# A change to a kernel

A Trainium2 kernel in raw Bass. Each change is traced through the code before it is run; then its result is given, and at the end why.

## The inputs

The reference program's inputs, by name, type and shape:

~~~text
x: float32 [4, 512, 512]
ctx_512: float32 [4, 512, 128]
L0_xattn_W0: float32 [8, 128, 64]
L0_xattn_a_self0: float32 [8, 64]
L0_xattn_a_neigh0: float32 [8, 64]
L0_xattn_b0: float32 [8, 64]
L0_xattn_W1: float32 [8, 512, 64]
L0_xattn_a_self1: float32 [8, 64]
L0_xattn_a_neigh1: float32 [8, 64]
L0_xattn_b1: float32 [8, 64]
L0_ffn_gate_w: float32 [8, 512]
L0_ffn_gate_proj: float32 [8, 352, 512]
L0_ffn_up_proj: float32 [8, 352, 512]
L0_ffn_down_proj: float32 [8, 512, 352]
L1_xattn_W_k: float32 [128, 128]
L1_xattn_b_k: float32 [128]
L1_xattn_ln_gamma: float32 [512]
L1_xattn_ln_beta: float32 [512]
L1_ffn_w_gate: float32 [512, 2048]
L1_ffn_w_up: float32 [512, 2048]
L1_ffn_w_down: float32 [2048, 512]
~~~

## The kernel

This version passes the check below. Parts that the changes do not touch are left out, as marked.

~~~python
from contextlib import ExitStack
from itertools import islice
import concourse.bass as bass
from concourse import mybir
F32 = mybir.dt.float32
F32R = mybir.dt.float32r
BF16 = mybir.dt.bfloat16
I32 = mybir.dt.int32
ALU = mybir.AluOpType
ACT = mybir.ActivationFunctionType
AX = mybir.AxisListType
P = 128
B, N, D = 4, 512, 512
T = B * N // P
TB = N // P
# ... lines 16 to 22 left out
EPS = 1e-5
# ... lines 24 to 32 left out
def load_expert(sp, rt, dram, e, gate_up=True, down=True):
    at = slice(e, e + 1) if isinstance(e, int) else bass.ds(e, 1)
# ... lines 35 to 40 left out
class Chain:
    def __init__(self, eng, sem):
        self.eng, self.sem, self.n = eng, sem, 0
    def link(self, ins):
        self.n += 1
        ins.then_inc(self.sem, 1)
        self.eng.wait_ge(self.sem, self.n)
def product3(eng, out, lhs_hi, lhs_lo, rhs_hi, rhs_lo, start, stop):
    eng.matmul(out, lhs_hi, rhs_lo, start=start, stop=False)
    eng.matmul(out, lhs_lo, rhs_hi, start=False, stop=False)
    return eng.matmul(out, lhs_hi, rhs_hi, start=False, stop=stop)
class Norm:
    def __init__(self, tag, sb, sem, X, ident, negh, banks, buffers=2):
        self.X, self.ident, self.negh, self.banks, self.nb = X, ident, negh, banks, buffers
        self.stats = sb(tag + "stats", [P, TB, 6], F32)
# ... lines 56 to 61 stand in the diff
        self.xn_ready = sem(tag + "xn_ready")
        self.turned = sem(tag + "turned")
        self.hi_done = sem(tag + "hi_done")
        self.lo_done = sem(tag + "lo_done")
    def dve_stats(self, chain, c):
        for i in range(TB):
            ins = chain.eng.bn_stats(self.stats[:, i, :], self.X[:, TB * c + i, :])
        chain.link(ins)
        for i in range(TB):
            ins = chain.eng.bn_aggr(self.mv[:, TB * c + i, :], self.stats[:, i, :])
        chain.link(ins)
        chain.eng.tensor_scalar(self.ve[:, TB * c:TB * c + TB], self.mv[:, TB * c:TB * c + TB, 1], EPS, None,
                                ALU.add).then_inc(self.var_ready, 1)
    def pool_rstd(self, eng, c):
# ... lines 76 to 81 stand in the diff
        if t >= self.nb:
            eng.wait_ge(self.turned, t - self.nb + 1)
        eng.tensor_scalar(self.xn[:, t % self.nb, :], self.X[:, t, :], self.mv[:, t, 0:1], self.rstd[:, t:t + 1],
                          ALU.subtract, ALU.mult).then_inc(self.xn_ready, 1)
    def pe_turn(self, eng, t):
        k = len(self.banks)
        bank = self.banks[t % k]
        eng.wait_ge(self.xn_ready, t + 1)
        if t >= k:
            eng.wait_ge(self.lo_done, t - k + 1)
        for d in range(DC):
            ins = eng.transpose(bank[:, P * d:P * d + P], self.xn[:, t % self.nb, P * d:P * d + P], self.ident[:, :])
        ins.then_inc(self.turned, 1)
    def act_hi(self, eng, t, hi):
        eng.wait_ge(self.turned, t + 1)
        eng.copy(hi, self.banks[t % len(self.banks)].rearrange("p (d n) -> p d n", d=DC)).then_inc(self.hi_done, 1)
    def dve_lo(self, eng, t, hi, lo):
        eng.wait_ge(self.hi_done, t + 1)
        eng.tensor_tensor(lo, self.banks[t % len(self.banks)].rearrange("p (d n) -> p d n", d=DC), hi.bitcast(F32),
                          ALU.subtract).then_inc(self.lo_done, 1)
def gat_one_hot(nc, outer, dram):
    X, ident, negh, flag = outer["X"], outer["ident"], outer["negh"], outer["flag"]
# ... lines 104 to 110 stand in the diff
        ctx_lo = sb("ctx_lo", [P, T, CTX], F32R)
        w_raw = sb("w_raw", [P, 1 + DC, H * FO])
        w_hi = sb("w_hi", [P, 1 + DC, H * FO], F32R)
        w_lo = sb("w_lo", [P, 1 + DC, H * FO], F32R)
        att = sb("att", [P, 2, H * FO])
        b0_col = sb("b0_col", [P, DC])
        b1_row = sb("b1_row", [P, D])
        stats = sb("stats", [P, TB, 6])
        mv = sb("mean_var", [P, T, 2])
        ve = sb("var_eps", [P, T])
        rstd = sb("rstd", [P, T])
# ... lines 122 to 154 left out
        var_ready, rstd_ready = sem("ga_var_ready"), sem("ga_rstd_ready")
        hot_ready, turned, pick_done = sem("ga_hot_ready"), sem("ga_turned"), sem("ga_pick_done")
# ... lines 157 to 160 left out
        o_done, z_exp, y_ready, x_added = sem("ga_o_done"), sem("ga_z_exp"), sem("ga_y_ready"), sem("ga_x_added")
        dve_chain = sem("ga_dve_chain")
        bounds_ready, bounds_turned = sem("ga_bounds_ready"), sem("ga_bounds_turned")
        pool_const = outer["pool_const"]
        steps = [(b if b < B else None, b - 1 if b >= 1 else None) for b in range(B + 1)]
        with nc.Block() as block:
            @block.sync
            def _(sp):
# ... lines 169 to 177 left out
                load_expert(sp, outer["route"], dram, 0)
# ... lines 179 to 182 left out
            def _(pool):
                pool.memset(ident[:, :], 0.0).then_inc(pool_const, 1)
                pool.memset(negh[:, :], -0.5).then_inc(pool_const, 1)
# ... lines 186 to 188 left out
                def rstd_of(b):
                    pool.wait_ge(var_ready, b + 1)
                    s = slice(TB * b, TB * b + TB)
                    pool.tensor_tensor(rstd[:, s], ve[:, s], negh[:, 0:TB], ALU.pow).then_inc(rstd_ready, 1)
# ... lines 193 to 199 left out
                def add_x(b, i):
                    t = TB * b + i
                    pool.wait_ge(y_ready, t + 1)
                    pool.tensor_tensor(X[:, t, :], X[:, t, :], zbuf[:, t % 2, :], ALU.add).then_inc(x_added, 1)
# ... lines 204 to 216 left out
            def _(pe):
                pe.wait_ge(pool_const, 3)
                def turn_hot(b, i):
# ... lines 220 to 226 left out
                    ins.then_inc(turned, 1)
# ... lines 228 to 288 left out
            def _(act):
# ... lines 290 to 296 left out
                def pick_of(b, i):
                    t = TB * b + i
                    act.wait_ge(turned, t + 1)
# ... lines 300 to 306 left out
                def elu_parts(b, fc):
# ... lines 308 to 311 left out
                    act.activation(ebuf[:, j % 2, :], HBANK[j % 2], ACT.Exp, bias=b0_col[:, fc:fc + 1])
                    act.activation(rbuf[:, j % 2, :], HBANK[j % 2], ACT.Relu, bias=b0_col[:, fc:fc + 1]).then_inc(h_act, 1)
# ... lines 314 to 320 left out
                def z_exp_of(b, n):
                    t = TB * b + n
                    act.wait_ge(ring_free, 2 * TB * b + TB + n + 1)
                    act.activation(zexp[:, t % 2, :], zbuf[:, t % 2, :], ACT.Exp).then_inc(z_exp, 1)
# ... lines 325 to 346 left out
            def _(dve):
                chain = Chain(dve, dve_chain)
                dve.wait_ge(pool_const, 3)
                def norm_stats(b):
                    dve.wait_ge(ld_x[b], 16)
                    for i in range(TB):
                        ins = dve.bn_stats(stats[:, i, :], X[:, TB * b + i, :])
                    chain.link(ins)
                    for i in range(TB):
                        ins = dve.bn_aggr(mv[:, TB * b + i, :], stats[:, i, :])
                    chain.link(ins)
                    dve.tensor_scalar(ve[:, TB * b:TB * b + TB], mv[:, TB * b:TB * b + TB, 1], EPS, None,
                                      ALU.add).then_inc(var_ready, 1)
                def one_hot(t):
                    if t % TB == 0:
                        dve.wait_ge(rstd_ready, t // TB + 1)
                    if t >= 2:
                        dve.wait_ge(turned, t - 1)
                    a = adj[:, t % 2, :]
                    chain.link(dve.tensor_scalar(a, X[:, t, :], mv[:, t, 0:1], rstd[:, t:t + 1], ALU.subtract,
                                                 ALU.mult))
# ... lines 368 to 376 left out
                def bound_part(layer):
# ... lines 378 to 381 left out
                    for k in ([0] if layer == 0 else range(1, 1 + DC)):
                        ins = dve.tensor_tensor(w_raw[:, k, :], w_raw[:, k, :], att[:, 0, :], ALU.mult)
                    chain.link(ins)
                    s = slice(0, 1) if layer == 0 else slice(1, 1 + DC)
# ... lines 386 to 410 left out
                def z_of(b, n):
                    t = TB * b + n
                    dve.wait_ge(o_done, t + 1)
                    if t >= 2:
                        dve.wait_ge(x_added, t - 1)
                    dve.tensor_tensor(zbuf[:, t % 2, :], RING[(2 * TB * b + TB + n) % 3], b1_row[:, :],
                                      ALU.add).then_inc(ring_free, 1)
                def elu_z(b, n):
# ... lines 419 to 421 left out
                    dve.scalar_tensor_tensor(out=zbuf[:, k, :], in0=zbuf[:, k, :], scalar=0.0,
                                             in1=zexp[:, k, :], op0=ALU.max, op1=ALU.add).then_inc(y_ready, 1)
# ... lines 424 to 452 left out
                chain.link(dve.tensor_scalar(tops[:, :, :], top[:, :, 0:2], MASK, None, ALU.mult))
# ... lines 454 to 460 left out
                chain.link(dve.tensor_tensor(hw[:, :], hcol[:, :], wmax[:, 1:1 + DC], ALU.mult))
# ... lines 462 to 464 left out
                dve.tensor_reduce(red[:, 0:1], row[0:1, 0:P], AX.X, ALU.min)
                dve.tensor_reduce(red[:, 1:2], row[0:1, P:2 * P], AX.X, ALU.max)
                dve.tensor_reduce(red[:, 2:3], row[0:1, 2 * P:3 * P], AX.X, ALU.max)
                chain.link(dve.tensor_reduce(red[:, 3:4], row[0:1, 3 * P:4 * P], AX.X, ALU.add))
                chain.link(dve.tensor_tensor(red[:, 4:5], red[:, 1:2], red[:, 2:3], ALU.mult))
                chain.link(dve.tensor_scalar(red[:, 5:7], red[:, 3:5], BOUND_MAX, None, ALU.is_le))
# ... lines 471 to 476 stand in the diff
    def link(self, ins):
        self.n += 1
        ins.then_inc(self.sem, 1)
        self.eng.wait_ge(self.sem, self.per * self.turn + self.n)
    def end(self):
        assert self.n == self.per, self.n
def gat_general(nc, outer, dram):
    X, ident, negh, ps = (outer[k] for k in ("X", "ident", "negh", "ps"))
    with ExitStack() as ctx:
        def sb(name, shape, dt=F32):
            return ctx.enter_context(nc.sbuf_tensor("gg_" + name, shape, dt))
        sems = []
        def sem(name):
            sems.append(nc.alloc_semaphore(name="gg_" + name))
            return sems[-1]
# ... lines 492 to 495 left out
        bias = sb("bias", [P, 2, D])
# ... lines 497 to 505 left out
        mv = sb("mv", [P, T, 2])
        st = sb("st", [P, 6])
        rstd = sb("rstd", [P, T])
# ... lines 509 to 512 left out
        nmax = sb("nmax", [P, 1])
        den = sb("den", [P, 1])
# ... lines 515 to 517 left out
        head_const, var_ready, rstd_ready, chain0 = sem("head_const"), sem("var_ready"), sem("rstd_ready"), sem("chain0")
        L = [{k: sem(f"{k}{layer}") for k in
              ("lhs_ready", "feat_done", "neigh_ready", "neigh_turned", "nT_ready", "spread", "spread_read",
               "sc_ready", "al_ready", "al_turned", "alT_ready", "mixed", "z_ready", "ez_ready", "y_ready", "y_turned",
               "chain_f", "chain_h", "chain_m", "chain_z", "mask_ready")} for layer in range(2)]
        with nc.Block() as block:
            @block.sync
            def _(sp):
# ... lines 526 to 529 left out
                for layer in range(2):
# ... lines 531 to 533 left out
                    sp.dma_start(bias[:, layer, :], dram[f"b{layer}"].broadcast_to([P, D])).then_inc(ld, 16)
            @block.gpsimd
            def _(pool):
# ... lines 537 to 540 left out
                pool.wait_ge(var_ready, 1)
                for c in range(B):
                    s = slice(TB * c, TB * c + TB)
                    pool.tensor_tensor(rstd[:, s], rstd[:, s], negh[:, 0:TB], ALU.pow).then_inc(rstd_ready, 1)
            @block.tensor
            def _(pe):
                pe.wait_ge(ld, 16 * 8)
                pe.wait_ge(head_const, 2)
                for layer in range(2):
# ... lines 550 to 559 left out
                    with pe.Fori(0, B) as b:
# ... lines 561 to 563 left out
                        with pe.Fori(0, TB) as i:
# ... lines 565 to 576 left out
                            if layer == 0:
                                pe.wait_ge(q["y_ready"], b * TB + i + 1)
# ... lines 579 to 582 left out
            def _(act):
                for layer in range(2):
                    q = L[layer]
                    with act.Fori(0, T) as t:
                        with act.Fori(0, H) as h:
                            n = t * H + h
                            act.wait_ge(q["sc_ready"], n + 1)
                            act.activation(al[:, :], sc[:, :], ACT.Exp, bias=nmax[:, 0:1],
                                           accum_out=den[:, 0:1]).then_inc(q["al_ready"], 1)
                        act.wait_ge(q["z_ready"], t + 1)
                        act.activation(ez[:, :], ez[:, :], ACT.Exp).then_inc(q["ez_ready"], 1)
            @block.vector
            def _(dve):
# ... lines 596 to 598 left out
                for t in range(T):
                    chain.link(dve.bn_stats(st[:, :], X[:, t, :]))
                    chain.link(dve.bn_aggr(mv[:, t, :], st[:, :]))
                dve.tensor_scalar(rstd[:, :], mv[:, :, 1], EPS, None, ALU.add).then_inc(var_ready, 1)
                dve.wait_ge(rstd_ready, B)
                for layer in range(2):
                    q = L[layer]
                    src, chunks = (cT, 1) if layer == 0 else (hT, DC)
                    with dve.Fori(0, T) as t:
# ... lines 608 to 611 left out
                        lc.link(dve.tensor_tensor(tmp[:, :], ps[:, 0, :], att[:, layer, 0, :], ALU.mult))
                        lc.link(dve.tensor_reduce(s_self[:, bass.ds(t, 1), :], tmp[:, :].rearrange("p (h o) -> p h o", h=H),
                                                  AX.X, ALU.add))
                        lc.link(dve.tensor_tensor(tmp[:, :], ps[:, 0, :], att[:, layer, 1, :], ALU.mult))
# ... lines 616 to 621 left out
                    with dve.Fori(0, B) as b:
# ... lines 623 to 627 left out
                        with dve.Fori(0, TB) as i:
# ... lines 629 to 631 left out
                            lc.link(dve.tensor_scalar(mask[:, :], X[:, bass.ds(t, 1), :], mv[:, bass.ds(t, 1), 0],
                                                      rstd[:, bass.ds(t, 1)], ALU.subtract, ALU.mult))
                            lc.link(dve.tensor_scalar(mask[:, :], mask[:, :], -1.0, None, ALU.add))
                            dve.tensor_scalar(mask[:, :], mask[:, :], MASK, None, ALU.mult).then_inc(q["mask_ready"], 1)
                            lc.end()
                            with dve.Fori(0, H) as h:
# ... lines 638 to 642 left out
                                lc.link(dve.scalar_tensor_tensor(out=sc[:, :], in0=sc[:, :], scalar=SLOPE, in1=sc[:, :],
                                                                 op0=ALU.mult, op1=ALU.max))
                                lc.link(dve.tensor_tensor(sc[:, :], sc[:, :], mask[:, :], ALU.add))
                                dve.tensor_reduce(nmax[:, 0:1], sc[:, :], AX.X, ALU.max,
# ... lines 647 to 650 left out
                                lc.link(dve.reciprocal(den[:, :], den[:, :]))
                                dve.wait_ge(q["mixed"], n + 1)
                                lc.link(dve.tensor_scalar(z[:, bass.ds(h * FO, FO)], ps[:, 4, 0:FO], den[:, 0:1], None,
                                                          ALU.mult))
                                lc.link(dve.tensor_copy(tmp[:, 0:1], den[:, 0:1]))
                                lc.end()
                            lc = LoopChain(dve, q["chain_z"], 3 if layer == 0 else 4, t)
                            lc.link(dve.tensor_tensor(z[:, :], z[:, :], bias[:, layer, :], ALU.add))
# ... lines 659 to 661 left out
                            if layer == 0:
                                dve.scalar_tensor_tensor(out=z[:, :], in0=z[:, :], scalar=0.0, in1=ez[:, :],
                                                         op0=ALU.max, op1=ALU.add).then_inc(q["y_ready"], 1)
# ... lines 665 to 672 left out
        nc.clear_and_free_semaphores(sems)
        nc.all_engine_barrier()
class Units:
    def __init__(self, tag, outer, U, R, slots, w_hi, w_lo, x_hi, x_lo, hid_hi, hid_lo, los):
        ps = outer["ps"]
        self.U, self.R, self.slots, self.los = U, R, slots, los
        self.w_hi, self.w_lo, self.x_hi, self.x_lo, self.hid_hi, self.hid_lo = w_hi, w_lo, x_hi, x_lo, hid_hi, hid_lo
        self.raw_gu, self.raw_dn, self.ld_gu, self.ld_dn = (outer[k] for k in ("raw_gu", "raw_dn", "ld_gu", "ld_dn"))
# ... lines 681 to 683 left out
        sem = outer["sem"]
# ... lines 685 to 694 left out
    def load_gate_up(self, sp, src, u, r):
        sp.wait_ge(self.gate_up_lo, self.R * u + (r - self.slots + 1))
        sp.dma_start(self.raw_gu[:, r % self.slots, :, :],
                     src[bass.ds(self.R * u + r, 1)].rearrange("o p k n -> (o p) k n")
                     ).then_inc(self.ld_gu[r % self.slots], 16)
# ... lines 700 to 703 left out
    def act_gate_up(self, act, u, r, first=False):
        uses = self.R // self.slots
        act.wait_ge(self.ld_gu[r % self.slots], 16 * uses * u + 16 * (r // self.slots + 1))
        if not first:
            act.wait_ge(self.products, self.at(u - 1, 3, r) + 1)
        act.copy(self.w_hi[:, r, 0:2, :], self.raw_gu[:, r % self.slots, :, :]).then_inc(self.gate_up_hi, 1)
# ... lines 710 to 714 left out
    def pool_gate_up(self, pool, u, r):
        pool.wait_ge(self.gate_up_hi, self.R * u + (r + 1))
        pool.tensor_tensor(self.w_lo[:, r, 0:2, :], self.raw_gu[:, r % self.slots, :, :],
# ... lines 718 to 722 left out
    def pe_gate_up(self, pe, u, c, first=False, between=None):
        s = slice(N * c, N * c + N)
        for r in range(self.R):
# ... lines 726 to 729 left out
            for k, bank in ((0, self.GATE), (1, self.UP)):
                for d in range(DC):
                    w = slice(P * d, P * d + P)
                    ins = product3(pe, bank[self.bank(c, r)], self.w_hi[:, r, k, w], self.w_lo[:, r, k, w],
                                   self.x_hi[:, d, s], self.x_lo[:, d, s], d == 0, d == DC - 1)
# ... lines 735 to 738 left out
    def pe_down(self, pe, u, c):
# ... lines 740 to 743 left out
        for i in range(TB):
            pe.wait_ge(self.acc_free, 16 * u + (4 * c + i + 1))
            s = slice(P * i, P * i + P)
# ... lines 747 to 765 left out
    def dve_hid(self, dve, u, c, r, sg, out):
        dve.wait_ge(self.silu, self.at(u, c, r) + 1)
        k = self.bank(c, r)
        dve.tensor_tensor(out, sg[:, k, :], self.UP[k], ALU.mult).then_inc(self.hid_made, 1)
    def dve_wait_acc(self, dve, u, c, i):
        dve.wait_ge(self.acc_done, 16 * u + (4 * c + i + 1))
def route(nc, outer, dram):
    X, ident, negh, ps, sem, rt = (outer[k] for k in ("X", "ident", "negh", "ps", "sem", "route"))
    J = 2 * T
    XN = 4
    with ExitStack() as ctx:
        def sb(name, shape, dt=F32):
            return ctx.enter_context(nc.sbuf_tensor("r_" + name, shape, dt))
        x_hi = sb("x_hi", [P, DC, N], F32R)
        x_lo = sb("x_lo", [P, DC, N], F32R)
# ... lines 781 to 792 left out
        den = sb("den", [P, T])
# ... lines 794 to 817 left out
        norm = Norm("r_", sb, sem, X, ident, negh, [ps[:, 0, :], ps[:, 1, :]], XN)
# ... lines 819 to 825 left out
        with nc.Block() as block:
            @block.sync
            def _(sp):
                sp.dma_start(gw_raw[:, :, :], dram["gate_w"]).then_inc(ld_gw, 16)
                for t in range(T):
                    sp.wait_ge(norm.xn_ready, t + 1)
                    sp.dma_start(rt["xn_dram"][P * t:P * t + P, :], norm.xn[:, t % XN, :]).then_inc(xn_stored[t % XN], 16)
# ... lines 833 to 835 left out
            def _(pool):
# ... lines 837 to 846 left out
                for c in range(B):
                    norm.pool_rstd(pool, c)
# ... lines 849 to 855 left out
            def _(pe):
                for c in range(B):
                    for i in range(TB):
                        norm.pe_turn(pe, TB * c + i)
                    pe.wait_ge(norm.lo_done, TB * (c + 1))
# ... lines 861 to 864 left out
                    for d in range(DC):
                        ins = product3(pe, LG[0:E, :], gw_hi[:, d, :], gw_lo[:, d, :], x_hi[:, d, :], x_lo[:, d, :],
# ... lines 867 to 883 left out
            def _(act):
# ... lines 885 to 899 left out
                act.activation(ex[:, :, :], lg[:, :, :], ACT.Exp).then_inc(exped, 1)
            @block.vector
            def _(dve):
# ... lines 903 to 909 left out
                norm.dve_stats(chain, 0)
                for c in range(B):
                    if c + 1 < B:
                        norm.dve_stats(chain, c + 1)
                    for i in range(TB + 1):
                        t = TB * c + i
                        if i < TB:
                            if t >= XN:
                                dve.wait_ge(xn_stored[t % XN], 16 * (t // XN))
                            norm.dve_norm(dve, t)
                        if i >= 1:
                            norm.dve_lo(dve, t - 1, x_hi[:, :, P * (i - 1):P * i], x_lo[:, :, P * (i - 1):P * i])
# ... lines 922 to 930 left out
                link(dve.tensor_tensor(eq[:, :, :, :], eq[:, :, :, :],
                                       before_e[:, :, :].unsqueeze(1).broadcast_to([P, T, E, E]), ALU.mult))
# ... lines 933 to 937 left out
                link(dve.tensor_tensor(ex[:, :, :], keep[:, :, :], ex[:, :, :], ALU.mult))
                link(dve.tensor_reduce(den[:, :], ex[:, :, :], AX.X, ALU.add))
                link(dve.reciprocal(den[:, :], den[:, :]))
                link(dve.tensor_tensor(tw[:, :, :], ex[:, :, :], per_e(den[:, :]), ALU.mult))
                link(dve.tensor_copy(iota_f[:, :], iota_i[:, :]))
                link(dve.tensor_copy(tok_f[:, :], tok_i[:, :]))
                link(dve.tensor_scalar(steps[:, :], iota_f[:, 0:T], float(P), None, ALU.mult))
# ... lines 945 to 966 left out
                link(dve.tensor_scalar(cumb[:, z, :], start[:, :], float(P), 1.0, ALU.mult, ALU.add))
                link(dve.tensor_tensor(pos[:, :, :], pos[:, :, :], cumb[:, z, :].unsqueeze(1).broadcast_to([P, T, E]),
                                       ALU.add))
                link(dve.tensor_tensor(high[:, :, :], keep[:, :, :], pos[:, :, :], ALU.mult))
                link(dve.tensor_scalar(high[:, :, :], high[:, :, :], -1.0, None, ALU.add))
                link(dve.tensor_scalar(low[:, :, :], keep[:, :, :], -BIG, BIG - 1.0, ALU.mult, ALU.add))
# ... lines 973 to 983 left out
                dve.tensor_tensor(blk_hot[:, :, :].rearrange("p (t k) b -> p t (k b)", k=2),
                                  blk_hot[:, :, :].rearrange("p (t k) b -> p t (k b)", k=2),
                                  tok_f[:, :].unsqueeze(2).broadcast_to([P, T, 2 * REAL]), ALU.mult).then_inc(hot, 1)
                link(dve.tensor_tensor(low[:, :, :], low[:, :, :], per_e(pos2[:, :, 0]), ALU.is_equal))
                link(dve.tensor_tensor(low[:, :, :], low[:, :, :], tw[:, :, :], ALU.mult))
                link(dve.tensor_reduce(rt["weight"][:, :, 0], low[:, :, :], AX.X, ALU.add))
                link(dve.tensor_tensor(high[:, :, :], high[:, :, :], per_e(pos2[:, :, 1]), ALU.is_equal))
                link(dve.tensor_tensor(high[:, :, :], high[:, :, :], tw[:, :, :], ALU.mult))
                link(dve.tensor_reduce(rt["weight"][:, :, 1], high[:, :, :], AX.X, ALU.add))
# ... lines 993 to 999 left out
                for row, bit in ((1, NEXT), (2, MORE)):
                    link(dve.scalar_tensor_tensor(out=tabf[:, 0, :], in0=tabf[:, row, :], scalar=float(bit),
                                                  in1=tabf[:, 0, :], op0=ALU.mult, op1=ALU.add))
# ... lines 1003 to 1006 left out
def moe(nc, outer, dram):
    X, ident, ps, sem, rt = (outer[k] for k in ("X", "ident", "ps", "sem", "route"))
    FP = RE * P
    with ExitStack() as ctx:
        def sb(name, shape, dt=F32):
            return ctx.enter_context(nc.sbuf_tensor("m_" + name, shape, dt))
# ... lines 1013 to 1037 left out
        def table(eng, g):
            at = slice(g, g + 1) if isinstance(g, int) else bass.ds(g, 1)
            return eng.value_load(rt["table"][0:1, at], min_val=0, max_val=2 * MORE - 1)
# ... lines 1041 to 1044 left out
        def pipeline(eng, body):
            with eng.Fori(0, (REAL - 1) // 4) as i:
# ... lines 1047 to 1053 left out
        with nc.Block() as block:
            @block.sync
            def _(sp):
# ... lines 1057 to 1061 left out
                def body(g, j, i):
                    k = j % 2
                    sp.wait_ge(y_done, g + 2)
                    at = slice((g - 1) * P, g * P) if isinstance(g, int) else bass.ds((g - 1) * P, P)
# ... lines 1066 to 1077 left out
            def _(pool):
                def gather(g, b):
                    at = slice(g, g + 1) if isinstance(g, int) else bass.ds(g, 1)
                    pool.tensor_copy(index[b][:, :], rt["token"][:, at]).then_inc(index_ready, 1)
                    pool.wait_ge(index_ready, g + 1)
                    pool.tensor_tensor(spacer[:, :], ident[:, 0:1], ident[:, 0:1], ALU.mult)
# ... lines 1084 to 1100 left out
                split_down(1, slice(1, 2))
# ... lines 1102 to 1106 left out
            def _(pe):
# ... lines 1108 to 1151 left out
                product(GATE, 0, slice(0, 1), 0).then_inc(gate_done, 1)
                product(UP, 0, slice(0, 1), 1).then_inc(up_done, 1)
# ... lines 1154 to 1158 left out
            def _(act):
# ... lines 1160 to 1192 left out
                split(1, slice(1, 2), range(DC))
# ... lines 1194 to 1197 left out
            def _(dve):
# ... lines 1199 to 1202 left out
                def hidden(g, k):
                    dve.wait_ge(silu, g + 1)
                    dve.wait_ge(up_done, g + 1)
                    dve.tensor_tensor(hid[:, k, 0:FE], sg[:, k, :], UP[k], ALU.mult).then_inc(hid_made, 1)
# ... lines 1207 to 1236 left out
                split(1, slice(1, 2))
                split_down(1, slice(1, 2))
                pipeline(dve, body)
                hidden_lo(REAL - 1, 0)
def image_attention(nc, outer, dram):
    X, ident, negh, ps, sem, rt = (outer[k] for k in ("X", "ident", "negh", "ps", "sem", "route"))
    with ExitStack() as ctx:
        def sb(name, shape, dt=F32):
            return ctx.enter_context(nc.sbuf_tensor("a_" + name, shape, dt))
        pair = [sb(f"pair{k}", [P, D]) for k in range(2 * TB)]
        x_hi = sb("x_hi", [P, 2, DC, N], F32R)
        x_lo = sb("x_lo", [P, 2, DC, N], F32R)
# ... lines 1249 to 1265 left out
        mv = sb("mv", [P, T, 2])
        ve = sb("ve", [P, T])
        rs = sb("rs", [P, T])
        y = sb("y", [P, 2, N])
        nmax = sb("nmax", [P, T])
        prob = sb("prob", [P, 2, N])
        den = sb("den", [P, T])
        rden = sb("rden", [P, T])
        norm = Norm("a_", sb, sem, X, ident, negh, [ps[:, 0, :], ps[:, 1, :]])
# ... lines 1275 to 1278 left out
        kvT_done, kvT_made, kvT_hi_done, kvT_lo_done = (
            sem("a_" + n) for n in ("kvT_done", "kvT_made", "kvT_hi_done", "kvT_lo_done"))
        kv_turned, kv_hi_done, kv_lo_done = sem("a_kv_turned"), sem("a_kv_hi_done"), sem("a_kv_lo_done")
        o_done, o_hi_done, o_lo_done = sem("a_o_done"), sem("a_o_hi_done"), sem("a_o_lo_done")
        sim_done, sim_free = sem("a_sim_done"), sem("a_sim_free")
        var_ready, rs_ready, y_ready, prob_ready, x_added = (
# ... lines 1285 to 1291 stand in the diff
                sp.dma_start(wk_raw[:, :], dram["wkT"]).then_inc(ld_wk, 16)
                sp.dma_start(bk[:, :], dram["bk"]).then_inc(ld_wk, 16)
# ... lines 1294 to 1300 stand in the diff
                    sp.dma_start(outer["raw_dn"][:, r, :], dram["ffn_dn"][r]).then_inc(outer["ld_dn"][r], 16)
            @block.gpsimd
# ... lines 1303 to 1328 stand in the diff
                for b in range(B):
                    if b >= 1:
                        pe.wait_ge(kvT_made, b)
                    product3(pe, KVB, wk_hi[:, :], wk_lo[:, :], c_hi[:, N * b:N * b + N], c_lo[:, N * b:N * b + N],
                             True, True).then_inc(kvT_done, 1)
                    pe.wait_ge(kvT_made, b + 1)
# ... lines 1335 to 1340 left out
                for t in range(TB):
                    norm.pe_turn(pe, t)
                for b in range(B):
                    pe.wait_ge(norm.lo_done, TB * (b + 1))
                    if b >= 1:
                        pe.wait_ge(o_lo_done, b)
                    for j in range(TB):
                        ins = product3(pe, OB, kv_hi[:, b, j, :], kv_lo[:, b, j, :], x_hi[:, b % 2, j, :], x_lo[:, b % 2, j, :],
# ... lines 1349 to 1351 left out
                    for i in range(TB):
                        t = TB * b + i
                        if i == TB - 1 and b + 1 < B:
                            for n in range(TB * (b + 1), TB * (b + 2)):
                                norm.pe_turn(pe, n)
# ... lines 1357 to 1361 left out
            def _(act):
                act.wait_ge(ld_wk, 32)
                act.copy(wk_hi[:, :], wk_raw[:, :]).then_inc(in_hi, 1)
                act.wait_ge(ld_c, 16)
                act.copy(c_hi[:, :], c_raw[:, :]).then_inc(in_hi, 1)
                for b in range(B):
                    act.wait_ge(kvT_made, b + 1)
# ... lines 1369 to 1415 stand in the diff
                for b in range(B):
                    dve.wait_ge(kvT_done, b + 1)
                    if b >= 1:
                        dve.wait_ge(kv_turned, b)
# ... lines 1420 to 1428 stand in the diff
                    dve.wait_ge(kv_hi_done, b + 1)
                    dve.tensor_tensor(kv_lo[:, b, :, :], KTB.rearrange("p (j d) -> p j d", j=TB),
                                      kv_hi[:, b, :, :].bitcast(F32), ALU.subtract).then_inc(kv_lo_done, 1)
                def scores_norm(t):
                    sim, yt = SIM[t % 3], y[:, t % 2, :]
                    dve.wait_ge(sim_done, t + 1)
                    chain.link(dve.bn_stats(st[:, t % 2, :], sim))
                    chain.link(dve.bn_aggr(mv[:, t, :], st[:, t % 2, :]))
                    dve.tensor_scalar(ve[:, t:t + 1], mv[:, t, 1:2], EPS_ATT / SCALE ** 2, None,
                                      ALU.add).then_inc(var_ready, 1)
                    if t >= 2:
                        dve.wait_ge(prob_ready, t - 1)
                    chain.n += 1
                    dve.scalar_tensor_tensor(out=yt, in0=sim, scalar=mv[:, t, 0:1], in1=gamma[:, :], op0=ALU.subtract,
                                             op1=ALU.mult).then_inc(chain.sem, 1)
# ... lines 1444 to 1446 left out
                    dve.scalar_tensor_tensor(out=yt, in0=yt, scalar=rs[:, t:t + 1], in1=beta[:, :], op0=ALU.mult,
                                             op1=ALU.add).then_inc(chain.sem, 1)
                    dve.wait_ge(chain.sem, chain.n)
                    dve.tensor_reduce(nmax[:, t:t + 1], yt, AX.X, ALU.max, negate=True).then_inc(y_ready, 1)
                def add_prob(t):
                    dve.wait_ge(prob_ready, t + 1)
                    chain.link(dve.reciprocal(rden[:, t:t + 1], den[:, t:t + 1]))
# ... lines 1454 to 1474 stand in the diff
    HN = N // 2
    with ExitStack() as ctx:
        def sb(name, shape, dt=F32):
            return ctx.enter_context(nc.sbuf_tensor("f_" + name, shape, dt))
        x_hi = sb("x_hi", [P, DC, B * N], F32R)
        x_lo = sb("x_lo", [P, DC, B * N], F32R)
# ... lines 1481 to 1489 left out
        norm = Norm("f_", sb, sem, X, ident, negh, [ps[:, 4 + i, :] for i in range(TB)])
        mag_ready, mag_free, masked, dve_chain = sem("f_mag_ready"), sem("f_mag_free"), sem("f_masked"), sem("f_dve_chain")
        step_chain, stored = sem("f_step_chain"), sem("f_stored")
        u = Units("f_", outer, Q, RQ, 2, w_hi, w_lo, x_hi, x_lo, hid_hi, hid_lo, los=2)
        LINKS = 2 * 4
        with nc.Block() as block:
# ... lines 1496 to 1511 left out
            def _(pool):
                norm.pool_rstd(pool, 0)
                for r in range(RQ):
                    u.pool_gate_up(pool, 0, r)
                    if r + 1 < B:
                        norm.pool_rstd(pool, r + 1)
# ... lines 1518 to 1525 left out
            def _(pe):
                for t in range(TB):
                    norm.pe_turn(pe, t)
                pe.wait_ge(norm.lo_done, TB)
                turns = iter(range(TB, T))
                def turn_two():
                    for t in islice(turns, 2):
                        norm.pe_turn(pe, t)
                u.pe_gate_up(pe, 0, 0, first=True, between=turn_two)
                pe.wait_ge(norm.lo_done, T)
                u.pe_rest(pe)
            @block.scalar
            def _(act):
                def x_hi_of(t):
                    norm.act_hi(act, t, x_hi[:, :, P * t:P * t + P])
                for r in range(2):
                    u.act_gate_up(act, 0, r, first=True)
                for t in range(TB):
                    x_hi_of(t)
                def sparsify(q, c, first=False):
                    s = 8 * q + 2 * c
                    act.wait_ge(u.hid_made, u.at(q, c, RQ))
                    for h in range(2):
                        half = slice(HN * h, HN * h + HN)
# ... lines 1550 to 1554 left out
                    for h in range(2):
                        half = slice(HN * h, HN * h + HN)
                        act.wait_ge(masked, s + (h + 1))
                        act.copy(hid_hi[:, 0, :, half], hid[:, :, half]).then_inc(u.hid_hi_done, 1)
                for r in range(RQ):
                    for t in range(TB + 4 * r, min(TB + 4 * r + 4, T)):
                        x_hi_of(t)
# ... lines 1562 to 1584 left out
            def _(dve):
                chain = Chain(dve, dve_chain)
                def x_lo_of(t):
                    s = slice(P * t, P * t + P)
                    norm.dve_lo(dve, t, x_hi[:, :, s], x_lo[:, :, s])
                def norm_chunk(c):
                    for i in range(0, TB, 2):
                        for t in (TB * c + i, TB * c + i + 1):
                            norm.dve_norm(dve, t)
                        if i == 0 and c + 1 < B:
                            norm.dve_stats(chain, c + 1)
                        for t in (TB * c + i, TB * c + i + 1):
                            x_lo_of(t)
                norm.dve_stats(chain, 0)
# ... lines 1599 to 1611 left out
                def keep_two(q, c, h):
                    links = LINKS * 4 * q + LINKS * c + 4 * h
                    half = slice(HN * h, HN * h + HN)
# ... lines 1615 to 1634 left out
                    for r, (bound, op) in enumerate(((1.5, ALU.is_ge), (-0.5, ALU.is_le), (0.5, ALU.is_le),
                                                     (1.5, ALU.is_le))):
                        ins = dve.scalar_tensor_tensor(out=hid[:, r, half], in0=tally[:, r, :], scalar=bound,
                                                       in1=hid[:, r, half], op0=op, op1=ALU.mult)
# ... lines 1639 to 1641 left out
                def split(q, c, h):
                    half = slice(HN * h, HN * h + HN)
# ... lines 1644 to 1660 left out
def build(nc, dram, out):
    with ExitStack() as ctx:
        def sem(name):
            return ctx.enter_context(nc.semaphore(name))
        def sb(name, shape, dt=F32):
            return ctx.enter_context(nc.sbuf_tensor(name, shape, dt))
        outer = {
            "sem": sem,
            "X": sb("x", [P, T, D]),
            "ident": sb("ident", [P, P]),
            "negh": sb("minus_half", [P, TB]),
            "flag": sb("flag", [1, 1], I32),
            "ps": ctx.enter_context(nc.psum_tensor("ps", [P, 8, 512], F32)),
# ... lines 1674 to 1679 left out
        outer["raw_gu"] = raw[:, 0:4 * D].rearrange("p (s k n) -> p s k n", s=2, k=2)
        outer["raw_dn"] = raw[:, 4 * D:8 * D].rearrange("p (s n) -> p s n", s=RQ)
        route_ = outer["route"] = {
# ... lines 1683 to 1685 left out
            "weight": sb("weight", [P, T, 2]),
# ... lines 1687 to 1692 left out
        gat_one_hot(nc, outer, dram)
        holds = nc.values_load(outer["flag"][0:1, 0:1], min_val=0, max_val=1)
        with nc.If(holds == 0):
            gat_general(nc, outer, dram)
        with ExitStack() as experts:
# ... lines 1698 to 1700 left out
            route(nc, outer, dram)
            moe(nc, outer, dram)
        image_attention(nc, outer, dram)
        ffn(nc, outer, dram, out)
# ... lines 1705 to 1750 left out
~~~

## The check

Each version is built for the chip and then run in the instruction-level simulator with its race detector on. The run must end, and the outputs must be finite and agree with the reference within bounds. A version can fail by a data race, a semaphore race, a deadlock, NaN or inf, wrong values, a read of memory that it has not written, or a refusal by the build. The simulator fills memory that was never written with NaN and refuses most reads of bytes that still belong to an earlier tile. The race detector takes semaphore waits and drains, with what follows from them, as order. Queue order serves between TensorE's matmuls and transposes, except in the row-tile case below; on another engine it does not order a compute instruction's write after an earlier compute instruction's read, whatever the distance. It also counts as data races, when nothing orders them, two engines on one PSUM bank and 32-partition quadrant, reads included; two matmuls from different row tiles of one tiling mode into one bank and quadrant; and two Pool instructions in which different Q7 cores both read or both write the same 16 partitions, the cores being counted from each operand's start partition. A wait on an engine's compute instruction covers its earlier compute instructions. Most reads of SBUF or PSUM bytes last written under another tensor's name are refused, padding included.

## Change 1, to the kernel above

~~~diff
--- before.py
+++ after.py
@@ -56,6 +56,7 @@
         self.mv = sb(tag + "mean_var", [P, T, 2], F32)
         self.ve = sb(tag + "var_eps", [P, T], F32)
         self.rstd = sb(tag + "rstd", [P, T], F32)
+        self.nmean = sb(tag + "minus_mean", [P, T], F32)
         self.xn = sb(tag + "xn", [P, buffers, D], F32)
         self.var_ready = sem(tag + "var_ready")
         self.rstd_ready = sem(tag + "rstd_ready")
@@ -76,6 +77,29 @@
         eng.wait_ge(self.var_ready, c + 1)
         s = slice(TB * c, TB * c + TB)
         eng.tensor_tensor(self.rstd[:, s], self.ve[:, s], self.negh[:, 0:TB], ALU.pow).then_inc(self.rstd_ready, 1)
+    def dve_stats_for_act(self, chain, c):
+        for i in range(TB):
+            ins = chain.eng.bn_stats(self.stats[:, i, :], self.X[:, TB * c + i, :])
+        chain.link(ins)
+        for i in range(TB):
+            ins = chain.eng.bn_aggr(self.mv[:, TB * c + i, :], self.stats[:, i, :])
+        chain.link(ins)
+        s = slice(TB * c, TB * c + TB)
+        chain.eng.tensor_scalar(self.nmean[:, s], self.mv[:, s, 0], -1.0, None, ALU.mult)
+        chain.eng.tensor_scalar(self.ve[:, s], self.mv[:, s, 1], EPS, None, ALU.add).then_inc(self.var_ready, 1)
+    def pool_rstd_for_act(self, eng, c):
+        eng.wait_ge(self.var_ready, c + 1)
+        s = slice(TB * c, TB * c + TB)
+        eng.tensor_tensor(self.rstd[:, s], self.ve[:, s], self.negh[:, 0:TB], ALU.pow).then_inc(self.rstd_ready, 1)
+        eng.wait_ge(self.rstd_ready, 2 * c + 1)
+        eng.tensor_tensor(self.nmean[:, s], self.nmean[:, s], self.rstd[:, s], ALU.mult).then_inc(self.rstd_ready, 1)
+    def act_norm(self, eng, t):
+        if t % TB == 0:
+            eng.wait_ge(self.rstd_ready, 2 * (t // TB) + 2)
+        if t >= self.nb:
+            eng.wait_ge(self.turned, t - self.nb + 1)
+        eng.activation(self.xn[:, t % self.nb, :], self.X[:, t, :], ACT.Identity, bias=self.nmean[:, t:t + 1],
+                       scale=self.rstd[:, t:t + 1]).then_inc(self.xn_ready, 1)
     def dve_norm(self, eng, t):
         if t % TB == 0:
             eng.wait_ge(self.rstd_ready, t // TB + 1)
@@ -104,7 +128,10 @@
     with ExitStack() as ctx:
         def sb(name, shape, dt=F32):
             return ctx.enter_context(nc.sbuf_tensor("g_" + name, shape, dt))
-        sem = outer["sem"]
+        sems = []
+        def sem(name):
+            sems.append(nc.alloc_semaphore(name=name))
+            return sems[-1]
         ps = outer["ps"]
         ctx_raw = sb("ctx_raw", [P, T, CTX])
         ctx_hi = sb("ctx_hi", [P, T, CTX], F32R)
@@ -471,6 +498,8 @@
                 chain.link(dve.tensor_tensor(red[:, 5:6], red[:, 5:6], red[:, 6:7], ALU.mult))
                 chain.link(dve.tensor_tensor(red[:, 5:6], red[:, 5:6], red[:, 0:1], ALU.mult))
                 dve.tensor_copy(flag[:, :], red[:, 5:6])
+        nc.clear_and_free_semaphores(sems)
+        nc.all_engine_barrier()
 class LoopChain:
     def __init__(self, eng, sem, per, turn):
         self.eng, self.sem, self.per, self.turn, self.n = eng, sem, per, turn, 0
@@ -1285,7 +1314,7 @@
             sem("a_" + n) for n in ("svar_ready", "srs_ready", "y_ready", "prob_ready", "x_added"))
         dve_chain = sem("a_dve_chain")
         paired = [sem(f"a_paired{k}") for k in range(2 * TB)]
-        added = sem("a_added")
+        added, scaled, summed = sem("a_added"), sem("a_scaled"), sem("a_summed")
         with nc.Block() as block:
             @block.sync
             def _(sp):
@@ -1294,7 +1323,7 @@
                 sp.dma_start(c_raw[:, :], dram["ctxT"]).then_inc(ld_c, 16)
                 sp.dma_start(gamma[:, :], dram["gamma"].broadcast_to([P, N])).then_inc(ld_row, 16)
                 sp.dma_start(beta[:, :], dram["beta"].broadcast_to([P, N])).then_inc(ld_row, 16)
-                sp.wait_ge(added, 4 * TB)
+                sp.wait_ge(summed, 2 * TB)
                 for r in range(2):
                     sp.dma_start(outer["raw_gu"][:, r, :, :], dram["ffn_gu"][r]).then_inc(outer["ld_gu"][r], 16)
                 for r in range(RQ):
@@ -1303,26 +1332,41 @@
             def _(pool):
                 def gather(c, i):
                     for k in range(2):
-                        if c >= 1:
-                            pool.wait_ge(added, TB * (2 * (c - 1) + k) + i + 1)
+                        if c == 1:
+                            pool.wait_ge(added, TB * k + i + 1)
+                        if c >= 2:
+                            pool.wait_ge(summed, 2 * TB * (c - 2) + 2 * i + k + 1)
                         j = 2 * (TB * c + i) + k
                         pool.indirect_dma_start(out=pair[2 * i + k][:, :], out_offset=None, in_=rt["y_dram"],
                                                 in_offset=bass.IndirectOffsetOnAxis(ap=rt["slot"][:, j:j + 1], axis=0)
                                                 ).then_inc(paired[2 * i + k], 16)
+                def add_pair(c, i):
+                    t, n = TB * c + i, 2 * (TB * (c - 1) + i)
+                    for k in range(2):
+                        pool.wait_ge(scaled, n + k + 1)
+                        if k == 1:
+                            pool.wait_ge(summed, n + 1)
+                        pool.tensor_tensor(X[:, t, :], X[:, t, :], pair[2 * i + k][:, :], ALU.add).then_inc(summed, 1)
                 for i in range(TB):
                     gather(0, i)
-                norm.pool_rstd(pool, 0)
+                norm.pool_rstd_for_act(pool, 0)
                 for i in range(TB):
                     gather(1, i)
+                for i in range(TB):
+                    add_pair(1, i)
                 for b in range(B):
-                    if b + 1 < B:
-                        norm.pool_rstd(pool, b + 1)
                     for i in range(TB):
                         t = TB * b + i
                         pool.wait_ge(var_ready, t + 1)
                         pool.tensor_tensor(rs[:, t:t + 1], ve[:, t:t + 1], negh[:, 0:1], ALU.pow).then_inc(rs_ready, 1)
+                        if i == 0 and b + 1 < B:
+                            norm.pool_rstd_for_act(pool, b + 1)
                         if b + 2 < B:
                             gather(b + 2, i)
+                            if i >= 1:
+                                add_pair(b + 2, i - 1)
+                    if b + 2 < B:
+                        add_pair(b + 2, TB - 1)
             @block.tensor
             def _(pe):
                 pe.wait_ge(in_lo, 2)
@@ -1369,47 +1413,62 @@
                     act.copy(kvT_hi[:, b, :], kvT[:, :]).then_inc(kvT_hi_done, 1)
                     act.wait_ge(kv_turned, b + 1)
                     act.copy(kv_hi[:, b, :, :], KTB.rearrange("p (j d) -> p j d", j=TB)).then_inc(kv_hi_done, 1)
-                def x_hi_of(c):
-                    if c >= 2:
+                def x_norm(c, i):
+                    norm.act_norm(act, TB * c + i)
+                def x_hi_of(c, i):
+                    if c >= 2 and i == 0:
                         act.wait_ge(o_done, c - 1)
-                    for i in range(TB):
-                        norm.act_hi(act, TB * c + i, x_hi[:, c % 2, :, P * i:P * i + P])
-                x_hi_of(0)
+                    norm.act_hi(act, TB * c + i, x_hi[:, c % 2, :, P * i:P * i + P])
+                def scale_pair(c, i):
+                    for k in range(2):
+                        t, pk = TB * c + i, pair[2 * i + k]
+                        act.wait_ge(paired[2 * i + k], 16 * (c + 1))
+                        act.activation(pk[:, :], pk[:, :], ACT.Identity,
+                                       scale=rt["weight"][:, t, k:k + 1]).then_inc(scaled, 1)
+                def exp_of(t):
+                    act.wait_ge(y_ready, t + 1)
+                    if t >= 2:
+                        act.wait_ge(x_added, t - 1)
+                    act.activation(prob[:, t % 2, :], y[:, t % 2, :], ACT.Exp, bias=nmax[:, t:t + 1],
+                                   accum_out=den[:, t:t + 1]).then_inc(prob_ready, 1)
+                for i in (0, 2):
+                    x_norm(0, i)
+                    x_norm(0, i + 1)
+                    x_hi_of(0, i)
+                    x_hi_of(0, i + 1)
+                for i in range(TB):
+                    scale_pair(1, i)
                 for b in range(B):
                     act.wait_ge(o_done, b + 1)
                     if b >= 1:
                         act.wait_ge(sim_done, TB * b)
                     act.copy(o_hi[:, :], OB).then_inc(o_hi_done, 1)
-                    if b + 1 < B:
-                        x_hi_of(b + 1)
                     for i in range(TB):
-                        t = TB * b + i
-                        act.wait_ge(y_ready, t + 1)
-                        if t >= 2:
-                            act.wait_ge(x_added, t - 1)
-                        act.activation(prob[:, t % 2, :], y[:, t % 2, :], ACT.Exp, bias=nmax[:, t:t + 1],
-                                       accum_out=den[:, t:t + 1]).then_inc(prob_ready, 1)
+                        exp_of(TB * b + i)
+                        if b + 1 < B and i % 2 == 0:
+                            x_norm(b + 1, i)
+                            x_norm(b + 1, i + 1)
+                            x_hi_of(b + 1, i)
+                            x_hi_of(b + 1, i + 1)
+                        if b + 2 < B and i >= 1:
+                            scale_pair(b + 2, i - 1)
+                    if b + 2 < B:
+                        scale_pair(b + 2, TB - 1)
             @block.vector
             def _(dve):
                 chain = Chain(dve, dve_chain)
-                def add_pairs(c, slots=(0, 1)):
-                    for k in slots:
-                        for i in range(TB):
-                            t = TB * c + i
-                            dve.wait_ge(paired[2 * i + k], 16 * (c + 1))
-                            if k == 1:
-                                dve.wait_ge(added, 2 * TB * c + i + 1)
-                            dve.scalar_tensor_tensor(out=X[:, t, :], in0=pair[2 * i + k][:, :],
-                                                     scalar=rt["weight"][:, t, k:k + 1], in1=X[:, t, :],
-                                                     op0=ALU.mult, op1=ALU.add).then_inc(added, 1)
-                    dve.wait_ge(added, TB * (2 * c + slots[-1] + 1))
-                def ready(c):
-                    for i in range(TB + 1):
-                        if i < TB:
-                            norm.dve_norm(dve, TB * c + i)
-                        if i >= 1:
-                            s = slice(P * (i - 1), P * i)
-                            norm.dve_lo(dve, TB * c + i - 1, x_hi[:, c % 2, :, s], x_lo[:, c % 2, :, s])
+                def add_pairs(k):
+                    for i in range(TB):
+                        dve.wait_ge(paired[2 * i + k], 16)
+                        if k == 1:
+                            dve.wait_ge(added, i + 1)
+                        dve.scalar_tensor_tensor(out=X[:, i, :], in0=pair[2 * i + k][:, :],
+                                                 scalar=rt["weight"][:, i, k:k + 1], in1=X[:, i, :],
+                                                 op0=ALU.mult, op1=ALU.add).then_inc(added, 1)
+                    dve.wait_ge(added, TB * (k + 1))
+                def x_lo_of(c, i):
+                    s = slice(P * i, P * i + P)
+                    norm.dve_lo(dve, TB * c + i, x_hi[:, c % 2, :, s], x_lo[:, c % 2, :, s])
                 dve.wait_ge(in_hi, 2)
                 dve.tensor_tensor(wk_lo[:, :], wk_raw[:, :], wk_hi[:, :].bitcast(F32), ALU.subtract).then_inc(in_lo, 1)
                 dve.tensor_tensor(c_lo[:, :], c_raw[:, :], c_hi[:, :].bitcast(F32), ALU.subtract).then_inc(in_lo, 1)
@@ -1420,9 +1479,9 @@
                         dve.wait_ge(kvT_lo_done, b)
                     dve.tensor_scalar(kvT[:, :], KVB, bk[:, 0:1], None, ALU.add).then_inc(kvT_made, 1)
                     if b < 2:
-                        add_pairs(0, (b,))
+                        add_pairs(b)
                     if b == 2:
-                        norm.dve_stats(chain, 0)
+                        norm.dve_stats_for_act(chain, 0)
                     dve.wait_ge(kvT_hi_done, b + 1)
                     dve.tensor_tensor(kvT_lo[:, b, :], kvT[:, :], kvT_hi[:, b, :].bitcast(F32),
                                       ALU.subtract).then_inc(kvT_lo_done, 1)
@@ -1454,21 +1513,24 @@
                     dve.scalar_tensor_tensor(out=X[:, t, :], in0=prob[:, t % 2, :], scalar=rden[:, t:t + 1],
                                              in1=X[:, t, :], op0=ALU.mult, op1=ALU.add).then_inc(x_added, 1)
                 dve.wait_ge(ld_row, 32)
-                ready(0)
+                for i in range(TB):
+                    x_lo_of(0, i)
                 for b in range(B):
-                    if b + 1 < B:
-                        add_pairs(b + 1)
-                        norm.dve_stats(chain, b + 1)
                     dve.wait_ge(o_hi_done, b + 1)
                     dve.tensor_tensor(o_lo[:, :], OB, o_hi[:, :].bitcast(F32), ALU.subtract).then_inc(o_lo_done, 1)
-                    if b + 1 < B:
-                        ready(b + 1)
                     for i in range(TB):
                         t = TB * b + i
                         scores_norm(t)
                         dve.sem_inc(sim_free, 1)
                         if t >= 1:
                             add_prob(t - 1)
+                        if b + 1 < B:
+                            if i == 0:
+                                dve.wait_ge(summed, 2 * TB * (b + 1))
+                                norm.dve_stats_for_act(chain, b + 1)
+                            if i in (1, 2):
+                                x_lo_of(b + 1, 2 * i - 2)
+                                x_lo_of(b + 1, 2 * i - 1)
                 add_prob(T - 1)
 def ffn(nc, outer, dram, out):
     X, ident, negh, ps, sem = (outer[k] for k in ("X", "ident", "negh", "ps", "sem"))
~~~

### Trace

1. The hunks, in order.
   - Norm gains `nmean`, [P, T] F32, 64 bytes per partition for each of three Norm objects.
   - Norm gains `dve_stats_for_act`, `pool_rstd_for_act` and `act_norm`. Besides `stats`, `X`, `negh` and the chain's semaphore, they touch `nmean`, `mv`, `ve`, `rstd`, `xn`, `var_ready`, `rstd_ready` (now two per chunk), `turned` and `xn_ready`.
   - `gat_one_hot` allocates its own semaphores, then clears and frees them and runs a barrier.
   - New semaphores `scaled` and `summed`; the sp weight load waits on `summed` 8 instead of `added` 16.
   - Pool gathers use new waits, and `add_pair` adds into X on Pool.
   - ACT normalises, scales pairs and interleaves this with the exps.
   - DVE keeps `add_pairs` for chunk 0 only; stats and lows move inside the score loop.

2. Is `nmean` ordered? DVE writes `self.nmean[:, s]` with no increment, then `ve` with `var_ready`. The check lets a wait on a compute instruction cover its engine's earlier compute instructions. Pool waits `var_ready` c+1, writes `rstd` (count 2c+1), waits `rstd_ready` 2c+1, then multiplies `nmean` in place (2c+2). ACT waits `2 * (t // TB) + 2`: 2 at t=0, 4 at t=4, 8 at t=12. Each chunk has its own columns. The bytes have a writer before every read, and the Pool read after write has its own wait.

3. Is the arithmetic and legality right? `scale*x + bias` = rstd·x − mean·rstd, equal to the old subtract and multiply. Both operands are [P,1] SBUF columns. The Trainium skill's ScalarE page gives scale and bias as immediates or per-partition pointers, and says identity is filler in every table set, so Exp and Identity do not clash. `rt["weight"][:, t, k:k+1]` is [P,1] as well. Shapes agree: `mv[:, s, 0]` is [P,4] like `nmean[:, s]`.

4. `stats` reuse between chunks: the last `bn_aggr` is linked, so the next `bn_stats` comes after the wait. `ve` columns are separate per chunk.

5. `gat_one_hot` semaphores. Could a clear meet a pending wait or increment? `nc.clear_and_free_semaphores(sems)` stands after the `with nc.Block()` body, followed by `nc.all_engine_barrier()`, the same shape as in `gat_general`. That alone does not settle order: it rests on the Block's end joining the engines, which the page does not print. The printed loads in `gat_one_hot` have waits (`ld_x[b]`, 16); the expert load goes through `rt`, not through these names. `pool_const` is read from `outer`, so it survives. Lines 122 to 154 are left out, so whether another semaphore leaves the function is not visible. No printed line uses a `ga_` one later. Nothing fails here on what is printed, with some remaining doubt.

6. Gather order on `pair`. Chunk 1 waits `added` TB*k+i+1; DVE raises it to i+1 in `add_pairs(0)` and 4+i+1 in `add_pairs(1)`, so slot (i,k) has been read. Chunk 2, i=3, k=1 waits `summed` 0+6+2 = 8, which is `add_pair(1,3)` k=1 (n=6, count 8). Chunk 3, i=0, k=0 waits 9, the first add of chunk 2 (n=8). Exact.

7. In-place scaling. ACT waits `paired` 16*(c+1): 32, 48, 64. Each slot receives one DMA per chunk; chunk 1's is issued after `added`, which follows DVE's wait on `paired` 16, and those of chunks 2 and 3 only after `summed`, which follows `scaled`, which follows ACT's wait. So no two DMAs share the count in flight. `add_pair` waits `scaled` n+k+1; ACT's order is chunk, i, k, the same numbering. For k=1 Pool also waits `summed` n+1, so the second read of X sees the first sum. All operands start at partition 0, so each Q7 core keeps its own 16 partitions.

8. X across engines. DVE waits `summed` 8, 16, 24 before the stats of chunks 1, 2, 3; the totals after them are exactly these. ACT reads X after `rstd_ready`, which follows those stats. Does `add_prob(t)` overwrite X while ACT still reads it? It waits `prob_ready` t+1, and `exp_of(t)` follows `act_norm(t)` on ACT. Covered. Chunk 0 sums come before `dve_stats_for_act(chain, 0)` through the `added` waits.

9. `xn` and the banks. ACT writes slot t%2 after `turned` t−1, so the transpose of t−2 is finished. `pe_turn` waits `lo_done` t−1, so ACT's and DVE's reads of that bank have ended. The `x_hi` half is overwritten at c=2 only after `o_done` 1; `x_lo` follows through `hi_done`.

10. Start-up deadlock? Pool: gathers of chunk 0, `var_ready` 1 (DVE at b==2 of the kv loop, which needs only those gathers), then chunk 1 gathers, then `add_pair(1,0)` awaiting `scaled`. ACT first does x_norm 0,1, x_hi 0,1, x_norm 2,3 (`turned` 1, 2), x_hi 2,3. PE turn 2 needs `lo_done` 1, and DVE runs its four `x_lo_of(0,i)` straight after `ld_row`. No wait reaches back to Pool. Then scale_pair(1,·) releases Pool.

11. Trip b=0. PE issues score products 0, 1, 2, then at i=3 turns 4 to 7 before the left-out rest. DVE i=0: scores 0, Pool gives rs, `summed` 8 met, stats 1. Pool then does rstd of chunk 1 and gather(2,0). ACT: exp 0, norms 4, 5 (`turned` 3, 4, met), x_hi 4 waits `turned` 5, reachable since PE's turn 4 needs `xn_ready` 5 and `lo_done` 3. DVE i=1: scores 1 needs rs 1, Pool i=1, no obstacle; add_prob 0; x_lo 4, 5. Pool i=1 waits `scaled` 9, raised by ACT after exp 1. ACT i=2: exp 2, norms 6, 7 (`turned` 5, 6), x_hi 6, 7; PE turn 7 needs `lo_done` 6, given by DVE at i=1. ACT then scales (2,1), Pool's wait for 12 ends, and rs 3 follows. PE goes on to product 3, whose bank was freed by score 0.

12. Middle and last. b=1: PE waits `lo_done` 8, reached at DVE i=2. Products 4, 5, 6 need scores 1, 2, 3 freed, all done. DVE i=0 add_prob 3 needs exp 3, before ACT's tail scaling, which waits only for gather(2,3). Pool ends with `add_pair(2,3)`, so `summed` 16 is met. b=2 has no gathers: `summed` 24 stands and rstd of chunk 3 is made. b=3 does rs, exp and add_prob, and has no norms or pair sums left.

13. The sp wait of 8 on `summed` comes after all chunk 1 adds, no cycle. Space growth is 64 bytes per Norm.

14. Weighing: every traced wait has its increment and each buffer its guard. The riskiest new access is Pool's gather over `pair` beside ACT's in-place scaling, closed by `pool.wait_ge(summed, 2 * TB * (c - 2) + 2 * i + k + 1)`. The remaining doubt is the semaphore clearing in `gat_one_hot`, with unseen lines. The forecast is a pass.

Verdict before the run: it passes the check (chance of passing: 86 in 100).

### Result

The version passed the check.

## Why change 1 passed

A near version deadlocked:

~~~text
DeadlockException: Deadlock detected!
simulate(): machine quiescent with 5 timeline(s) still parked — deadlock:
  The program has branches, so an instruction said to be still to come may never run.
  Core 0: SP is stuck at I-5904 (DMACopy, kernel.py:1328): a_added (Sem193) is 8 and must be >= 16. Everything found on this core that adds to it has run; DVE I-6626 (TensorScalarPtr, kernel.py:1465) is the last in program order.
[cut]
~~~

From that version to this one:

~~~diff
--- before.py
+++ after.py
@@ -1324,5 +1324,5 @@
                 sp.dma_start(gamma[:, :], dram["gamma"].broadcast_to([P, N])).then_inc(ld_row, 16)
                 sp.dma_start(beta[:, :], dram["beta"].broadcast_to([P, N])).then_inc(ld_row, 16)
-                sp.wait_ge(added, 4 * TB)
+                sp.wait_ge(summed, 2 * TB)
                 for r in range(2):
                     sp.dma_start(outer["raw_gu"][:, r, :, :], dram["ffn_gu"][r]).then_inc(outer["ld_gu"][r], 16)
~~~

The place where the near version broke was the sp wait before the weight loads. Before the change `added` counted every pair sum. The changed DVE code calls `add_pairs(b)` only for b = 0 and 1, and each call makes TB = 4 increments, so `added` ends at 8. Chunks 1 to 3 are summed by Pool in `add_pair`, which increments `summed` 8 times a chunk.

The line `sp.wait_ge(summed, 2 * TB)` therefore waits for 8, reached when the last add of chunk 1 has run. None of those adds reads what these loads bring (`ffn_gu`, `ffn_dn`), so no cycle arises.

The near version kept `sp.wait_ge(added, 4 * TB)`, a threshold of 16. Its message reports `a_added` at 8 needing 16, with everything found that adds to it already run. In the kernel before the change, `add_pairs` ran for all chunks on DVE, and 16 was reached after chunk 1. The new line keeps that same point: chunks 0 and 1 summed, since chunk 1 follows chunk 0's `added` waits through the gathers.

The rule comes from the code and the message: a wait above the total of all increments never ends. The other new waits hold by count, `summed` 8, 16 and 24 before the stats of chunks 1, 2 and 3. The version was not run on a chip.

The trace in hindsight. The forecast was right. Step 13 decided the place the near version broke: the sp wait of 8 on `summed` comes after all chunk 1 adds. It did not count that `added` now stops at 8, though steps 6 and 8 hold the needed counts. Step 5 rested on left-out lines for the Block's end and for other `gat_one_hot` semaphores; the passing run settles that doubt for the simulator only. Step 11's claim about product 3's bank also leaned on left-out TensorE lines.

To carry over. When work that increments a semaphore moves to another engine with a new semaphore, recount the old semaphore's total and check every remaining wait on it, on idle-looking queues such as sync too.
